# A change to a kernel

A Trainium2 kernel in Tile for eight cores. Each change is traced through the code before it is run; then its result is given, and at the end why.

## The inputs

From the reference program:

~~~python
kernel_name = 'mk_prb_d1_jaxref_r8_9901a1'
~~~

The reference program's inputs, by name, type and shape, before any split over the cores:

~~~text
L0_attn_x: bfloat16 [2, 512, 256]
L0_attn_Wq: bfloat16 [256, 256]
L0_attn_Wk: bfloat16 [256, 64]
L0_attn_Wv: bfloat16 [256, 64]
L0_attn_Wo: bfloat16 [256, 256]
L0_ffn_SU_ug: bfloat16 [256]
L0_ffn_SU_dp: bfloat16 [1024]
L0_ffn_Wscale_ug: bfloat16 [2048]
L0_ffn_Wscale_dp: bfloat16 [256]
L0_ffn_W_up: bfloat16 [1024, 256]
L0_ffn_W_gate: bfloat16 [1024, 256]
L0_ffn_W_down: bfloat16 [256, 1024]
~~~

## The kernel

This version passes the check below. Lines that stand in the diff are not repeated here, as marked.

~~~python
# ... lines 1 to 3 stand in the diff
from concourse.libnrt import PhysicalAddress, get_dma_mask_from_physical, logical_to_physical_core_id
BF = mybir.dt.bfloat16
F32 = mybir.dt.float32
ALU = mybir.AluOpType
ACTF = mybir.ActivationFunctionType
AX = mybir.AxisListType
GROUPS = [list(range(8))]
def input_shard_spec():
    g = ("core_b", "hbm")
    return {
        "L0_attn_x": ("core_a", None, None),
        "L0_ffn_W_up": (g, None),
        "L0_ffn_W_gate": (g, None),
        "L0_ffn_SU_dp": (g,),
    }
def _const_tables():
    bf = ml_dtypes.bfloat16
    p = np.arange(128)
    ident = np.eye(128, dtype=np.float32)
    had = np.array([[(-1.0) ** bin(a & b).count("1") for b in p] for a in p], dtype=np.float32)
# ... lines 24 to 39 stand in the diff
    return es
def kernel(tc, ins, outs):
    nc = tc.nc
    out = outs[0]
# ... lines 44 to 306 stand in the diff
                me = arm.pa.phys
                dst = logical_to_physical_core_id(base, arm.node_id_4)
                pa = PhysicalAddress.from_phys(dst, node_id=arm.node_id_4)
                es = _mask(me, dst, 16)
                mask = sum(1 << e for e in es[:8])
                cc.remote_dma_fused([bass.RemoteDMATransfer(dma_engine_mask=mask, srcs=[fin[:]],
                                     dsts=[bass.Dst(gath[:, rank, :], rid=pa.rid, pnc=pa.pnc, write_sem=s_out.sem)])])
                if rank == 0:
                    cc.wait_inc(s_out, 64, acquire=[gath[:]])
        ov = out[:, :, :].rearrange("b (p i) d -> p b (i d)", i=4)
        nc.sync.dma_start(out=ov, in_=gath[:].rearrange("p (b i) d -> p b (i d)", b=2))
~~~

## The check

Each version is built for the chip and then run in the instruction-level simulator with its race detector on. The run must end, and the outputs must be finite and agree with the reference within bounds. A version can fail by a data race, a semaphore race, a deadlock, NaN or inf, wrong values, a read of memory that it has not written, or a refusal by the build. The simulator fills memory that was never written with NaN and refuses most reads of bytes that still belong to an earlier tile. Tile gives a tile its slot at its first write; tiles of one tag take their slots in the order in which the code first writes them, while other ready work may be reordered; a deadlock over slots is found when the kernel is built.

## Change 1, to the kernel above

~~~diff
--- before.py
+++ after.py
@@ -1,3 +1,4 @@
+from contextlib import ExitStack
 import numpy as np
 import ml_dtypes
 from concourse import bass, mybir
@@ -24,16 +25,35 @@
     sel = np.zeros((128, 4, 32), np.float32)
     for q in p:
         sel[q, :, q % 32] = 1.0
-    common = np.concatenate([ident, had, -had, sel.reshape(128, 128)], axis=1).astype(bf)
-    own = np.zeros((4, 128, 136), np.float32)
+    aug = np.zeros((128, 8), np.float32)
+    aug[:, 0] = p % 32 == 16
+    common = np.concatenate([ident, aug, had, -had, sel.reshape(128, 128)], axis=1).astype(bf)
+    own = np.zeros((4, 128, 640), np.float32)
     h4 = np.array([[(-1.0) ** bin(a & b).count("1") for b in range(4)] for a in range(4)])
     for i in range(4):
         key = (4 * np.arange(32)[None, :] + np.arange(4)[:, None]).reshape(-1)
         tok = 4 * (p % 32) + i
         own[i, :, 0:128] = np.where(key[None, :] > tok[:, None], -1e30, 0.0)
-        own[i, :, 128:132] = h4[i][None, :]
-        own[i, :, 132] = (p % 32 == 16).astype(np.float32)
+        for a in range(4):
+            own[i, :, 128 + 128 * a:256 + 128 * a] = h4[i, a] * ident
     return common, own.astype(bf)
+ORDER = """
+xe1:A xe0:D wtr0:P svT:D xq0:D we0:D xq1:D K0:P K1:P diag0:D Q0:P Q1:P we1:A fold1:P qT3:D kT:A diag1:D suh:G
+A3:P qTr:D m3_1:D svb:P m3_0:D svT2:A A20_2:P wF1:A fold0:P wF0:A dT0:P p3lo:P dT1:P m20_3:D dTe:A m20_2:D
+g1:P g0:P q3lo:D A20_0:P B3_0:P sgh:G th1:A m3_2:D m3_3:D sc1:G sc2:G th0:A h1_1:D e3_1:A e3_0:A u1:P us1:A
+V:P m20_0:D p20hi:P u0:P us0:A gwm:P m20_1:D vaug:A q20hi:D h1_0:D p20lo:P q20lo:D p3hi:P gwe:A B20_2:P
+e20_3:A A1_2:P q3hi:D e20_2:A B20_0:P h_0:D m1_2:D h_1:D B3_2:P e3_2:A A1_0:P e20_0:A dn0:P m1_3:D m1_1:D
+dn1:P e3_3:A m1_0:D p1:P q1:D pe0:A pv20_0:P pv20_3:P pv20_2:P B1:P e20_1:A e1_2:A pv3_0:P pv3_3:P pe1:D
+pv3_1:P pv3_2:P pv20_1:P e1_0:A f20a:D pv1_2:P pv1_0:P e1_1:A send:G e1_3:A pv1_1:P f3a:D pv1_3:P f1a:D
+f20b:P f3b:P f20c:D FX:P f1b:P f3c:D f1c:D FR:P FW:P fin:D
+"""
+BANKS = """
+a1_0:2 a1_1:6 a1_2:6 a1_3:1 a20_0:2 a20_1:0 a20_2:1 a20_3:7 a3_0:0 a3_1:4 a3_2:3 a3_3:5 b1_0:2 b1_1:7 b1_2:6
+b1_3:1 b20_0:5 b20_1:3 b20_2:0 b20_3:2 b3_0:7 b3_1:4 b3_2:4 b3_3:7 dp:2 fp0:6 fp1:2 gp:7 kp:0 n1:2 n20hi:4
+n20lo:5 n3hi:4 n3lo:0 op:1 pg0:1 pg1:6 po0:0 po1:4 pu0:3 pu1:5 pv1:6 pv20:5 pv3:0 qp:1 svp:3 svp2:6 tp1:6
+tp20:5 tp3:0 tw0:4 tw1:2 tx0:0 tx1:1 vp:6
+"""
+NWARM = 9
 def _mask(src, dst, n, skip=0):
     free = get_dma_mask_from_physical(src, dst)
     es = [e for e in range(16) if free >> e & 1]
@@ -44,263 +64,444 @@
     common_np, own_np = _const_tables()
     common_d = nc.inline_tensor(common_np, name="ctab")
     own_d = nc.inline_tensor(own_np, name="otab")
-    pid_sp = nc.sync.partition_id()
-    i_sp = pid_sp & 3
-    pid_pe = nc.tensor.partition_id()
-    i_pe = pid_pe & 3
+    ET = mybir.EngineType
     x_d = ins["L0_attn_x"]
     with (
         tc.sbuf_pool(name="const", bufs=1) as cp,
         tc.sbuf_pool(name="work", bufs=1) as wp,
         tc.sbuf_pool(name="rot", bufs=3) as rp,
-        tc.psum_pool(name="ps", bufs=8) as pp,
+        ExitStack() as stack,
+        tc.manual_schedule(),
     ):
-        def ps(dt=F32):
-            n = 512 if dt == F32 else 1024
-            return pp.tile([128, n], dt, name="ps", tag="ps")
+        order = [e.split(":") for e in ORDER.split()]
+        bank_of = {k: int(v) for k, v in (e.split(":") for e in BANKS.split())}
+        pools = [stack.enter_context(tc.psum_pool(name=f"pb{b}", bufs=1)) for b in range(8)]
+        tiles = {}
+        def T(name, dt=F32):
+            if name not in tiles:
+                b = bank_of[name]
+                tiles[name] = pools[b].tile([128, 512 if dt == F32 else 1024], dt, name=f"pb{b}", tag=f"pb{b}")
+            return tiles[name]
         x_sb = cp.tile([128, 4, 256], BF, name="x_sb")
         xv = x_d[0].rearrange("(p i) d -> p i d", i=4)
+        common = cp.tile([128, 520], BF, name="common")
+        wk_sb = cp.tile([128, 2, 64], BF, name="wk_sb")
+        wq_sb = cp.tile([128, 2, 256], BF, name="wq_sb")
+        own = cp.tile([128, 640], BF, name="own")
+        wv_sb = cp.tile([128, 2, 64], BF, name="wv_sb")
+        up_sb = cp.tile([128, 2, 256], BF, name="up_sb")
+        ga_sb = cp.tile([128, 2, 256], BF, name="ga_sb")
+        sva = cp.tile([6, 128], BF, name="sva")
+        svb = cp.tile([4, 128], BF, name="svb")
+        wd_sb = cp.tile([128, 2, 1024], BF, name="wd_sb")
+        wo_sb = cp.tile([64, 4, 256], BF, name="wo_sb")
+        x_own = cp.tile([128, 256], BF, name="x_own")
+        std = wp.tile([128, 4], F32, name="std")
+        eps = wp.tile([128, 1], F32, name="eps")
+        dmy = wp.tile([128, 8], F32, name="dmy")
+        fill = wp.tile([128, 512], BF, name="fill")
+        wkp = cp.tile([128, 2, 4, 32], BF, name="wkp")
+        wqp = cp.tile([128, 2, 4, 4, 32], BF, name="wqp")
+        nmz = wp.tile([128, 4, 4, 32], BF, name="nmz")
+        vaug = wp.tile([128, 4, 4, 17], BF, name="vaug")
+        gath = wp.tile([128, 8, 256], BF, name="gath")
+        def kxm(w):
+            return w[:, :].rearrange("(c p) n -> p c n", p=128)
         nc.sync.dma_start(out=x_sb[:, 0:2, :], in_=xv[:, 0:2, :])
-        common = cp.tile([128, 512], BF, name="common")
         nc.scalar.dma_start(out=x_sb[:, 2:4, :], in_=xv[:, 2:4, :])
-        nc.scalar.dma_start(out=common[:], in_=common_d[:, :])
-        ident = common[:, 0:128]
-        had = common[:, 128:256]
-        nhad = common[:, 256:384]
-        sel = common[:, 384:512]
-        wk_sb = cp.tile([128, 2, 64], BF, name="wk_sb")
-        nc.sync.dma_start(out=wk_sb[:], in_=ins["L0_attn_Wk"][:, :].rearrange("(c p) n -> p c n", p=128))
-        wq_sb = cp.tile([128, 2, 256], BF, name="wq_sb")
-        nc.sync.dma_start(out=wq_sb[:], in_=ins["L0_attn_Wq"][:, :].rearrange("(c p) n -> p c n", p=128))
-        own = cp.tile([128, 136], BF, name="own")
+        nc.vector.memset(fill[:], 0.0)
+        nc.vector.memset(eps[:], 1e-5)
+        nc.vector.memset(dmy[:], 1.0)
+        nc.scalar.activation(out=dmy[:, 5:6], in_=eps[:], func=ACTF.Sqrt)
+        nc.vector.memset(wkp[:], 0.0)
+        nc.vector.memset(wqp[:], 0.0)
+        nc.vector.memset(nmz[:], 0.0)
+        nc.vector.memset(vaug[:], 1.0)
+        wu = pools[bank_of["tw0"]].tile([128, 512], F32, name="wu", tag=f"pb{bank_of['tw0']}")
+        for k in range(NWARM):
+            nc.tensor.matmul(wu[:], lhsT=fill[:, 0:128], rhs=fill[:], start=True, stop=True)
+        nc.scalar.dma_start(out=common[:, 0:136], in_=common_d[:, 0:136])
+        nc.sync.dma_start(out=wk_sb[:], in_=kxm(ins["L0_attn_Wk"]))
+        nc.scalar.dma_start(out=ga_sb[:], in_=kxm(ins["L0_ffn_W_gate"]))
+        nc.sync.dma_start(out=up_sb[:], in_=kxm(ins["L0_ffn_W_up"]))
+        nc.scalar.dma_start(out=wq_sb[:], in_=kxm(ins["L0_attn_Wq"]))
+        nc.gpsimd.dma_start(out=sva[0:2, :], in_=ins["L0_ffn_SU_ug"][:].rearrange("(c p) -> c p", p=128))
+        nc.gpsimd.dma_start(out=sva[2:4, :], in_=ins["L0_ffn_SU_dp"][:].rearrange("(c p) -> c p", p=128))
+        nc.gpsimd.dma_start(out=sva[4:6, :], in_=ins["L0_ffn_Wscale_dp"][:].rearrange("(c p) -> c p", p=128))
+        nc.gpsimd.memset(gath[:], 0.0)
+        i_ve = nc.vector.partition_id() & 3
+        nc.vector.tensor_copy(out=dmy[:, 4:5], in_=dmy[:, bass.ds(i_ve, 1)])
+        i_sp = nc.sync.partition_id() & 3
         nc.sync.dma_start(out=own[:], in_=own_d[bass.ds(i_sp, 1), :, :].rearrange("o p n -> p (o n)"))
-        mneg = own[:, 0:128]
-        wv_sb = cp.tile([128, 2, 64], BF, name="wv_sb")
-        nc.sync.dma_start(out=wv_sb[:], in_=ins["L0_attn_Wv"][:, :].rearrange("(c p) n -> p c n", p=128))
-        up_sb = cp.tile([128, 2, 256], BF, name="up_sb")
-        nc.scalar.dma_start(out=up_sb[:], in_=ins["L0_ffn_W_up"][:, :].rearrange("(c p) n -> p c n", p=128))
-        ga_sb = cp.tile([128, 2, 256], BF, name="ga_sb")
-        nc.sync.dma_start(out=ga_sb[:], in_=ins["L0_ffn_W_gate"][:, :].rearrange("(c p) n -> p c n", p=128))
-        sv = cp.tile([10, 128], BF, name="sv")
+        nc.sync.dma_start(out=common[:, 136:520], in_=common_d[:, 136:520])
         wsu = ins["L0_ffn_Wscale_ug"][:].rearrange("(u i c p) -> u i c p", u=2, i=4, c=2)
         for u in range(2):
-            nc.sync.dma_start(out=sv[2 * u:2 * u + 2, :], in_=wsu[u, bass.ds(i_sp, 1), :, :].rearrange("i c p -> (i c) p"))
-        nc.sync.dma_start(out=sv[4:6, :], in_=ins["L0_ffn_SU_ug"][:].rearrange("(c p) -> c p", p=128))
-        nc.sync.dma_start(out=sv[6:8, :], in_=ins["L0_ffn_SU_dp"][:].rearrange("(c p) -> c p", p=128))
-        nc.sync.dma_start(out=sv[8:10, :], in_=ins["L0_ffn_Wscale_dp"][:].rearrange("(c p) -> c p", p=128))
-        wd_sb = cp.tile([128, 2, 1024], BF, name="wd_sb")
-        nc.sync.dma_start(out=wd_sb[:], in_=ins["L0_ffn_W_down"][:, :].rearrange("(c p) n -> p c n", p=128))
-        wo_sb = cp.tile([64, 4, 256], BF, name="wo_sb")
+            nc.sync.dma_start(out=svb[2 * u:2 * u + 2, :], in_=wsu[u, bass.ds(i_sp, 1), :, :].rearrange("i c p -> (i c) p"))
+        nc.sync.dma_start(out=wd_sb[:], in_=kxm(ins["L0_ffn_W_down"]))
+        nc.sync.dma_start(out=wv_sb[:], in_=kxm(ins["L0_attn_Wv"]))
         wov = ins["L0_attn_Wo"][:, :].rearrange("(g h d) e -> g d h e", g=4, h=4)
         for g in range(4):
             nc.sync.dma_start(out=wo_sb[16 * g:16 * g + 16], in_=wov[g])
-        wkp = cp.tile([128, 2, 4, 32], BF, name="wkp")
-        wqp = cp.tile([128, 2, 4, 4, 32], BF, name="wqp")
-        nc.gpsimd.memset(wkp[:], 0.0)
-        nc.gpsimd.memset(wqp[:], 0.0)
-        nmz = wp.tile([128, 4, 4, 32], BF, name="nmz")
-        nc.gpsimd.memset(nmz[:], 0.0)
-        vaug = wp.tile([128, 4, 4, 17], BF, name="vaug")
-        nc.gpsimd.memset(vaug[:], 1.0)
+        nc.sync.dma_start(out=x_own[:], in_=xv[:, bass.ds(i_sp, 1), :].rearrange("p o d -> p (o d)"))
+        ident = common[:, 0:128]
+        aug = common[:, 128:129]
+        had = common[:, 136:264]
+        nhad = common[:, 264:392]
+        sel = common[:, 392:520]
+        mneg = own[:, 0:128]
         xn = wp.tile([128, 4, 256], BF, name="xn")
         mv = wp.tile([128, 4, 2], F32, name="mv")
         rstd = wp.tile([128, 4], F32, name="rstd")
-        std = wp.tile([128, 4], F32, name="std")
-        eps = wp.tile([128, 1], F32, name="eps")
-        nc.gpsimd.memset(eps[:], 1e-5)
-        for t in range(4):
+        def bn(t):
             st = rp.tile([128, 6], F32, name="st")
             nc.vector.bn_stats(out=st[:], in_=x_sb[:, t, :])
+            return st
+        def ag(t, st):
             nc.vector.bn_aggr(out=mv[:, t, :], in_=st[:])
-        for hf in range(2):
-            s = slice(2 * hf, 2 * hf + 2)
+        def sq(hf):
+            s = slice(hf, 4, 2)
             nc.scalar.activation(out=std[:, s], in_=mv[:, s, 1], func=ACTF.Sqrt, bias=eps[:, 0:1])
+        def rc(hf):
+            s = slice(hf, 4, 2)
             nc.vector.reciprocal(out=rstd[:, s], in_=std[:, s])
-        for t in range(4):
+        xnT = wp.tile([128, 2, 4, 4, 32], BF, name="xnT")
+        tx = [T("tx0", BF), T("tx1", BF)]
+        def nrm(t):
             nc.vector.tensor_scalar(out=xn[:, t, :], in0=x_sb[:, t, :], scalar1=mv[:, t, 0:1], scalar2=rstd[:, t:t + 1],
                                     op0=ALU.subtract, op1=ALU.mult)
+            for c in range(2):
+                nc.tensor.transpose(tx[c][:, t * 128:(t + 1) * 128], xn[:, t, c * 128:(c + 1) * 128], ident)
+        wT = wp.tile([128, 2, 512], BF, name="wT")
+        def wtr(hc):
+            t = T(f"tw{hc}", BF)
+            for u, w in ((1, ga_sb), (0, up_sb)):
+                for c in range(2):
+                    nc.tensor.transpose(t[:, u * 256 + c * 128:u * 256 + (c + 1) * 128], w[:, c, hc * 128:(hc + 1) * 128], ident)
+        s0, s1 = bn(0), bn(1)
+        ag(0, s0)
+        ag(1, s1)
+        sq(0)
+        s2, s3 = bn(2), bn(3)
+        rc(0)
+        ag(2, s2)
+        ag(3, s3)
+        sq(1)
+        nc.tensor.transpose(T("svp", BF)[:, 0:6], sva[:], ident[0:6, 0:6])
+        nrm(0)
+        nrm(1)
+        wtr(1)
+        rc(1)
+        nrm(2)
+        nrm(3)
+        nc.scalar.activation(out=dmy[:, 6:7], in_=std[:, 3:4], func=ACTF.Exp)
         nc.gpsimd.tensor_copy(out=wkp[:, :, :, 0:16], in_=wk_sb[:].rearrange("p c (g d) -> p c g d", g=4))
         for c in range(2):
             nc.gpsimd.tensor_copy(out=wqp[:, c, :, :, 0:16], in_=wq_sb[:, c, :].rearrange("p (g h d) -> p h g d", g=4, h=4))
-        xnT = wp.tile([128, 2, 4, 4, 32], BF, name="xnT")
-        for c in range(2):
-            tp = ps(BF)
-            for t in range(4):
-                nc.tensor.transpose(tp[:, t * 128:(t + 1) * 128], xn[:, t, c * 128:(c + 1) * 128], ident)
-            src = tp[:, 0:512].rearrange("p (i kb q) -> p i kb q", i=4, kb=4)
-            dst = xnT[:, c].rearrange("p kb i q -> p i kb q")
-            if c == 0:
-                nc.vector.tensor_copy(out=dst, in_=src)
-            else:
-                nc.scalar.copy(out=dst, in_=src)
-        own32 = wp.tile([128, 8], F32, name="own32")
-        nc.vector.tensor_copy(out=own32[:], in_=own[:, 128:136])
-        kT = wp.tile([128, 4, 4, 32], BF, name="kT")
-        kp = ps()
-        for c in range(2):
-            nc.tensor.matmul(kp[:], lhsT=wkp[:, c].rearrange("p g d -> p (g d)"), rhs=xnT[:, c].rearrange("p kb i q -> p (kb i q)"),
-                             start=(c == 0), stop=(c == 1))
-        nc.scalar.activation(out=kT[:].rearrange("p kb i q -> p (kb i q)"), in_=kp[:],
-                             func=ACTF.Identity, scale=0.25, bias=own32[:, 4:5])
-        qT = wp.tile([128, 4, 4, 32], BF, name="qT")
-        qp = ps()
-        qv = qp[:].rearrange("p (j h q) -> p j h q", j=4, h=4)
-        first = True
-        for c in range(2):
-            for h in range(4):
-                nc.tensor.matmul(qv[:, :, h, :], lhsT=wqp[:, c, h].rearrange("p g d -> p (g d)"),
-                                 rhs=xnT[:, c, :, bass.ds(i_pe, 1), :].rearrange("p kb o q -> p kb (o q)"),
-                                 start=first, stop=(c == 1), skip_group_check=True)
-                first = False
-        nc.vector.tensor_copy(out=qT[:].rearrange("p j h q -> p (j h q)"), in_=qp[:])
-        vp = ps()
-        for kb in range(4):
-            for c in range(2):
-                nc.tensor.matmul(vp[:, kb * 64:(kb + 1) * 64], lhsT=xnT[:, c, kb].rearrange("p i q -> p (i q)"),
-                                 rhs=wv_sb[:, c, :], start=(c == 0), stop=(c == 1))
-        nc.scalar.copy(out=vaug[:, :, :, 0:16], in_=vp[:, 0:256].rearrange("p (kb g d) -> p kb g d", kb=4, g=4))
-        svp = ps(BF)
-        nc.tensor.transpose(svp[:, 0:10], sv[:], ident[0:10, 0:10])
-        svT = wp.tile([128, 10], F32, name="svT")
-        nc.vector.tensor_copy(out=svT[:], in_=svp[:, 0:10])
+        svT = wp.tile([128, 6], F32, name="svT")
+        svT2 = wp.tile([128, 4], F32, name="svT2")
+        suh = wp.tile([128, 2], F32, name="suh")
         sgh = wp.tile([128, 2], F32, name="sgh")
         sc = wp.tile([128, 2], F32, name="sc")
-        suh = wp.tile([128, 2], F32, name="suh")
-        wss = wp.tile([128, 2, 4], F32, name="wss")
-        nc.gpsimd.tensor_scalar(out=sgh[:], in0=svT[:, 2:4], scalar1=0.5, scalar2=None, op0=ALU.mult)
-        nc.gpsimd.tensor_mul(out=sc[:], in0=sgh[:], in1=svT[:, 0:2])
-        nc.gpsimd.tensor_mul(out=sc[:], in0=sc[:], in1=svT[:, 6:8])
-        nc.gpsimd.tensor_scalar(out=suh[:], in0=svT[:, 4:6], scalar1=1.0 / 16.0, scalar2=None, op0=ALU.mult)
-        for co in range(2):
-            nc.gpsimd.tensor_scalar(out=wss[:, co, :], in0=own32[:, 0:4], scalar1=svT[:, 8 + co:9 + co], scalar2=None, op0=ALU.mult)
-        diag = wp.tile([128, 2, 4, 128], BF, name="diag")
-        for co in range(2):
-            for a in range(4):
-                nc.gpsimd.tensor_scalar(out=diag[:, co, a, :], in0=ident, scalar1=wss[:, co, a:a + 1], scalar2=None, op0=ALU.mult)
-        wT = wp.tile([128, 2, 512], BF, name="wT")
-        for hc in range(2):
-            tp = ps(BF)
-            for u, w in enumerate((up_sb, ga_sb)):
-                for c in range(2):
-                    nc.tensor.transpose(tp[:, u * 256 + c * 128:u * 256 + (c + 1) * 128], w[:, c, hc * 128:(hc + 1) * 128], ident)
-            nc.vector.tensor_copy(out=wT[:, hc, :], in_=tp[:, 0:512])
+        xq = wp.tile([128, 2, 4, 32], BF, name="xq")
+        kT = wp.tile([128, 4, 4, 32], BF, name="kT")
+        qT = wp.tile([128, 4, 4, 32], BF, name="qT")
+        qTf = qT[:].rearrange("p j h q -> p (j h q)")
+        diag = wp.tile([128, 2, 512], BF, name="diag")
         wF = wp.tile([128, 2, 512], BF, name="wF")
-        for m in range(2):
-            fp = ps()
-            for c in range(2):
-                nc.tensor.matmul(fp[:], lhsT=(nhad if (m and c) else had), rhs=wT[:, c, :], start=(c == 0), stop=(c == 1))
-            nc.scalar.activation(out=wF[:, m, :], in_=fp[:], func=ACTF.Identity, scale=suh[:, m:m + 1])
         dT = wp.tile([128, 2, 256], BF, name="dT")
-        dp = ps()
-        for bc in range(2):
-            for co in range(2):
-                for a in range(4):
-                    nc.tensor.matmul(dp[:, bc * 256 + co * 128:bc * 256 + (co + 1) * 128],
-                                     lhsT=wd_sb[:, co, a * 256 + bc * 128:a * 256 + (bc + 1) * 128], rhs=diag[:, co, a, :],
-                                     start=(a == 0), stop=(a == 3))
-        nc.scalar.copy(out=dT[:].rearrange("p b e -> p (b e)"), in_=dp[:])
         gw = wp.tile([128, 2, 256], BF, name="gw")
-        gp = ps()
-        for m in range(2):
-            for c in range(2):
-                nc.tensor.matmul(gp[:, m * 256:(m + 1) * 256], lhsT=(nhad if (m and c) else had), rhs=dT[:, c, :],
-                                 start=(c == 0), stop=(c == 1))
-        nc.scalar.mul(out=gw[:].rearrange("p b e -> p (b e)"), in_=gp[:], mul=1.0 / 32.0)
+        qa = wp.tile([128, 4, 128], BF, name="qa")
         hT = wp.tile([128, 2, 512], BF, name="hT")
-        def ffn(m):
-            pg, pu = ps(), ps()
-            for u, pt in ((1, pg), (0, pu)):
-                for c in range(2):
-                    nc.tensor.matmul(pt[:], lhsT=wF[:, c, u * 256 + m * 128:u * 256 + (m + 1) * 128],
-                                     rhs=xnT[:, c].rearrange("p kb i q -> p i kb q"), start=(c == 0), stop=(c == 1))
-            th = rp.tile([128, 512], F32, name="th")
-            nc.scalar.activation(out=th[:], in_=pg[:], func=ACTF.Tanh, scale=sgh[:, m:m + 1])
-            h1 = rp.tile([128, 512], F32, name="h1")
-            nc.vector.scalar_tensor_tensor(out=h1[:], in0=th[:], scalar=1.0, in1=pg[:], op0=ALU.add, op1=ALU.mult)
-            nc.vector.scalar_tensor_tensor(out=hT[:, m, :], in0=h1[:], scalar=sc[:, m:m + 1], in1=pu[:], op0=ALU.mult, op1=ALU.mult)
         parts = wp.tile([128, 4, 256], BF, name="parts")
         recv = wp.tile([128, 4, 256], BF, name="recv")
-        gath = wp.tile([128, 8, 256], BF, name="gath")
-        nc.gpsimd.memset(gath[:], 0.0)
-        def ffn_down():
-            for ih in range(2):
-                po = ps()
+        attT = wp.tile([64, 4, 4, 32], BF, name="attT")
+        fin = wp.tile([128, 256], BF, name="fin")
+        def copy(e, out, in_):
+            if e == "A":
+                nc.scalar.copy(out=out, in_=in_)
+            else:
+                nc.vector.tensor_copy(out=out, in_=in_)
+        def scaled(e, out, in_, ap):
+            if e == "A":
+                nc.scalar.activation(out=out, in_=in_, func=ACTF.Identity, scale=ap)
+            else:
+                nc.vector.tensor_scalar(out=out, in0=in_, scalar1=ap, scalar2=None, op0=ALU.mult)
+        OPS = {}
+        def xe(c):
+            src = tx[c][:, 0:512].rearrange("p (i kb q) -> p i kb q", i=4, kb=4)
+            return lambda e: copy(e, xnT[:, c].rearrange("p kb i q -> p i kb q"), src)
+        def kmm(c):
+            return lambda e: nc.tensor.matmul(T("kp")[:], lhsT=wkp[:, c].rearrange("p g d -> p (g d)"),
+                                              rhs=xnT[:, c].rearrange("p kb i q -> p (kb i q)"), start=(c == 0), stop=(c == 1))
+        def qmm(c):
+            def f(e):
+                qv = T("qp")[:].rearrange("p (j h q) -> p j h q", j=4, h=4)
+                for h in range(4):
+                    nc.tensor.matmul(qv[:, :, h, :], lhsT=wqp[:, c, h].rearrange("p g d -> p (g d)"), rhs=xq[:, c],
+                                     start=(c == 0 and h == 0), stop=(c == 1), skip_group_check=True)
+            return f
+        for c in range(2):
+            OPS[f"wtr{c}"] = lambda e, c=c: wtr(c)
+            OPS[f"xe{c}"] = xe(c)
+            OPS[f"xq{c}"] = lambda e, c=c: nc.vector.tensor_copy(
+                out=xq[:, c], in_=xnT[:, c, :, bass.ds(i_ve, 1), :].rearrange("p kb o q -> p kb (o q)"))
+            OPS[f"we{c}"] = lambda e, c=c: copy(e, wT[:, c, :], T(f"tw{c}")[:, 0:512])
+            OPS[f"K{c}"] = kmm(c)
+            OPS[f"Q{c}"] = qmm(c)
+            OPS[f"diag{c}"] = lambda e, c=c: nc.vector.tensor_scalar(
+                out=diag[:, c, :], in0=own[:, 128:640], scalar1=svT[:, 4 + c:5 + c], scalar2=None, op0=ALU.mult)
+        OPS["svT"] = lambda e: copy(e, svT[:], T("svp")[:, 0:6])
+        OPS["suh"] = lambda e: nc.gpsimd.tensor_scalar(out=suh[:], in0=svT[:, 0:2], scalar1=1.0 / 16.0, scalar2=None, op0=ALU.mult)
+        def kT_ev(e):
+            if e == "A":
+                nc.scalar.activation(out=kT[:].rearrange("p kb i q -> p (kb i q)"), in_=T("kp")[:], func=ACTF.Identity, scale=0.25, bias=aug)
+            else:
+                nc.vector.tensor_scalar(out=kT[:].rearrange("p kb i q -> p (kb i q)"), in0=T("kp")[:], scalar1=0.25, scalar2=augf[:, 0:1],
+                                        op0=ALU.mult, op1=ALU.add)
+        OPS["kT"] = kT_ev
+        OPS["qT3"] = lambda e: copy(e, qTf[:, 384:512], T("qp")[:, 384:512])
+        OPS["qTr"] = lambda e: copy(e, qTf[:, 0:384], T("qp")[:, 0:384])
+        def fold(m):
+            def f(e):
+                for c in range(2):
+                    nc.tensor.matmul(T(f"fp{m}")[:], lhsT=(nhad if (m and c) else had), rhs=wT[:, c, :], start=(c == 0), stop=(c == 1))
+            return f
+        def svb_t(e):
+            nc.tensor.transpose(T("svp2", BF)[:, 0:4], svb[:], ident[0:4, 0:4])
+        OPS["svb"] = svb_t
+        OPS["svT2"] = lambda e: copy(e, svT2[:], T("svp2")[:, 0:4])
+        OPS["sgh"] = lambda e: nc.gpsimd.tensor_scalar(out=sgh[:], in0=svT2[:, 2:4], scalar1=0.5, scalar2=None, op0=ALU.mult)
+        OPS["sc1"] = lambda e: nc.gpsimd.tensor_mul(out=sc[:], in0=sgh[:], in1=svT2[:, 0:2])
+        OPS["sc2"] = lambda e: nc.gpsimd.tensor_mul(out=sc[:], in0=sc[:], in1=svT[:, 2:4])
+        def v_mm(e):
+            for kb in range(4):
+                for c in range(2):
+                    nc.tensor.matmul(T("vp")[:, kb * 64:(kb + 1) * 64], lhsT=xnT[:, c, kb].rearrange("p i q -> p (i q)"),
+                                     rhs=wv_sb[:, c, :], start=(c == 0), stop=(c == 1))
+        OPS["V"] = v_mm
+        OPS["vaug"] = lambda e: copy(e, vaug[:, :, :, 0:16], T("vp")[:, 0:256].rearrange("p (kb g d) -> p kb g d", kb=4, g=4))
+        def dT_mm(bc):
+            def f(e):
+                for co in range(2):
+                    for a in range(4):
+                        nc.tensor.matmul(T("dp")[:, bc * 256 + co * 128:bc * 256 + (co + 1) * 128],
+                                         lhsT=wd_sb[:, co, a * 256 + bc * 128:a * 256 + (bc + 1) * 128],
+                                         rhs=diag[:, co, a * 128:(a + 1) * 128], start=(a == 0), stop=(a == 3))
+            return f
+        OPS["dTe"] = lambda e: copy(e, dT[:].rearrange("p b e -> p (b e)"), T("dp")[:])
+        def gw_mm(e):
+            for m in range(2):
+                for c in range(2):
+                    nc.tensor.matmul(T("gp")[:, m * 256:(m + 1) * 256], lhsT=(nhad if (m and c) else had), rhs=dT[:, c, :],
+                                     start=(c == 0), stop=(c == 1))
+        def gw_ev(e):
+            o = gw[:].rearrange("p b e -> p (b e)")
+            if e == "A":
+                nc.scalar.mul(out=o, in_=T("gp")[:], mul=1.0 / 32.0)
+            else:
+                nc.vector.tensor_scalar(out=o, in0=T("gp")[:], scalar1=1.0 / 32.0, scalar2=None, op0=ALU.mult)
+        OPS["gwm"] = gw_mm
+        OPS["gwe"] = gw_ev
+        def a_mm(js, gs):
+            def f(e):
+                nm = "".join(map(str, js))
+                off = 0
+                for j in js:
+                    n = (j + 1) * 128
+                    for g in gs:
+                        r = slice(32 * g, 32 * g + 32)
+                        nc.tensor.matmul(T(f"a{nm}_{g}")[:, off:off + n], lhsT=qT[r, j].rearrange("p h q -> p (h q)"),
+                                         rhs=kT[r, 0:j + 1].rearrange("p kb i q -> p (kb i q)"), start=(off == 0), stop=False, skip_group_check=True)
+                    for g in gs:
+                        r = slice(32 * g, 32 * g + 32)
+                        nc.tensor.matmul(T(f"a{nm}_{g}")[:, off + n - 128:off + n], lhsT=sel[r, :], rhs=mneg[r, :],
+                                         start=False, stop=True, skip_group_check=True)
+                    off += n
+            return f
+        def a_red(js, g):
+            def f(e):
+                nm = "".join(map(str, js))
+                off = 0
+                for j in js:
+                    n = (j + 1) * 128
+                    nc.vector.tensor_reduce(out=nmz[:, j, g, 16:17], in_=T(f"a{nm}_{g}")[:, off:off + n], axis=AX.X, op=ALU.max, negate=True)
+                    off += n
+            return f
+        def jsl(js):
+            return slice(js[-1], js[0] + 1, 2) if len(js) == 2 else slice(js[0], js[0] + 1)
+        def place(js, name, g0=0, g1=4):
+            def f(e):
+                nmp = T(name)
+                for k, j in enumerate(sorted(js)):
+                    nc.tensor.matmul(nmp[32 * g0:32 * g1, k * 128:(k + 1) * 128], lhsT=nmz[:, j, g0:g1].rearrange("p g d -> p (g d)"), rhs=ident,
+                                     start=True, stop=True, skip_group_check=True)
+            return f
+        def qadd(js, name, g0=0, g1=4):
+            def f(e):
+                n = len(js)
+                r = slice(32 * g0, 32 * g1)
+                nc.vector.tensor_tensor(out=qa[r, jsl(js), :], in0=T(name)[r, 0:128 * n].rearrange("p (j n) -> p j n", j=n),
+                                        in1=qT[r, jsl(js)].rearrange("p j h q -> p j (h q)"), op=ALU.add)
+            return f
+        def b_mm(js, gs):
+            def f(e):
+                nm = "".join(map(str, js))
+                off = 0
+                for j in js:
+                    n = (j + 1) * 128
+                    for kb in range(j + 1):
+                        for g in gs:
+                            r = slice(32 * g, 32 * g + 32)
+                            nc.tensor.matmul(T(f"b{nm}_{g}")[:, off + kb * 128:off + (kb + 1) * 128], lhsT=kT[r, kb].rearrange("p i q -> p (i q)"),
+                                             rhs=qa[r, j, :], start=(kb == 0 and off == 0), stop=False, skip_group_check=True)
+                    for g in gs:
+                        r = slice(32 * g, 32 * g + 32)
+                        nc.tensor.matmul(T(f"b{nm}_{g}")[:, off + n - 128:off + n], lhsT=mneg[r, :], rhs=sel[r, :],
+                                         start=False, stop=True, skip_group_check=True)
+                    off += n
+            return f
+        P = {}
+        def b_exp(js, g):
+            def f(e):
+                nm = "".join(map(str, js))
+                n = sum(j + 1 for j in js) * 128
+                P[nm, g] = wp.tile([128, n], BF, name=f"P{nm}_{g}")
+                nc.scalar.activation(out=P[nm, g][:], in_=T(f"b{nm}_{g}")[:, 0:n], func=ACTF.Exp)
+            return f
+        def pvmul(js, g):
+            def f(e):
+                nm = "".join(map(str, js))
+                pv = T("pv" + nm)
+                off = 0
+                for j in js:
+                    o = sorted(js).index(j) * 68 + g * 17
+                    for kb in range(j + 1):
+                        nc.tensor.matmul(pv[:, o:o + 17], lhsT=P[nm, g][:, off + kb * 128:off + (kb + 1) * 128], rhs=vaug[:, kb, g, :],
+                                         start=(kb == 0), stop=(kb == j))
+                    off += (j + 1) * 128
+            return f
+        att = {}
+        def fin_a(js):
+            def f(e):
+                nm = "".join(map(str, js))
+                m = len(js)
+                rec = wp.tile([128, 4 * m], F32, name=f"rec{nm}")
+                pvv = T("pv" + nm)[:, 0:m * 68].rearrange("p (g d) -> p g d", g=4 * m)
+                nc.vector.reciprocal(out=rec[:].unsqueeze(2), in_=pvv[:, :, 16:17])
+                att[nm] = wp.tile([128, 4 * m, 16], BF, name=f"att{nm}")
+                nc.vector.tensor_tensor(out=att[nm][:], in0=pvv[:, :, 0:16], in1=rec[:].unsqueeze(2).broadcast_to([128, 4 * m, 16]), op=ALU.mult)
+            return f
+        def fin_b(js):
+            def f(e):
+                nm = "".join(map(str, js))
+                tp = T("tp" + nm, BF)
+                for k in range(len(js)):
+                    nc.tensor.transpose(tp[0:64, k * 128:(k + 1) * 128], att[nm][:, 4 * k:4 * k + 4].rearrange("p g d -> p (g d)"), ident)
+            return f
+        def fin_c(js):
+            def f(e):
+                nm = "".join(map(str, js))
+                m = len(js)
+                copy(e, attT[:, :, jsl(js), :].rearrange("p h j q -> p j h q"),
+                     T("tp" + nm)[0:64, 0:m * 128].rearrange("p (j h q) -> p j h q", j=m, h=4))
+            return f
+        OPS["A3"] = a_mm([3], (0, 1, 2, 3))
+        for p, nm in ((0, "lo"), (2, "hi")):
+            OPS[f"A20_{p}"] = a_mm([2, 0], (p, p + 1))
+            OPS[f"A1_{p}"] = a_mm([1], (p, p + 1))
+            OPS[f"p3{nm}"] = place([3], f"n3{nm}", p, p + 2)
+            OPS[f"q3{nm}"] = qadd([3], f"n3{nm}", p, p + 2)
+            OPS[f"p20{nm}"] = place([2, 0], f"n20{nm}", p, p + 2)
+            OPS[f"q20{nm}"] = qadd([2, 0], f"n20{nm}", p, p + 2)
+            OPS[f"B3_{p}"] = b_mm([3], (p, p + 1))
+            OPS[f"B20_{p}"] = b_mm([2, 0], (p, p + 1))
+        OPS["p20"] = place([2, 0], "n20")
+        OPS["q20"] = qadd([2, 0], "n20")
+        OPS["p1"] = place([1], "n1")
+        OPS["q1"] = qadd([1], "n1")
+        OPS["B1"] = b_mm([1], (0, 1, 2, 3))
+        for g in range(4):
+            for nm, js in (("3", [3]), ("20", [2, 0]), ("1", [1])):
+                OPS[f"m{nm}_{g}"] = a_red(js, g)
+                OPS[f"e{nm}_{g}"] = b_exp(js, g)
+                OPS[f"pv{nm}_{g}"] = pvmul(js, g)
+        for nm, js in (("3", [3]), ("20", [2, 0]), ("1", [1])):
+            OPS[f"f{nm}a"] = fin_a(js)
+            OPS[f"f{nm}b"] = fin_b(js)
+            OPS[f"f{nm}c"] = fin_c(js)
+        def ffn_mm(m, u):
+            def f(e):
+                for c in range(2):
+                    nc.tensor.matmul(T(f"p{'ug'[u]}{m}")[:], lhsT=wF[:, c, u * 256 + m * 128:u * 256 + (m + 1) * 128],
+                                     rhs=xnT[:, c].rearrange("p kb i q -> p i kb q"), start=(c == 0), stop=(c == 1))
+            return f
+        th = [wp.tile([128, 512], BF, name=f"th{m}") for m in range(2)]
+        us = [wp.tile([128, 512], BF, name=f"us{m}") for m in range(2)]
+        h1 = [wp.tile([128, 512], BF, name=f"h1{m}") for m in range(2)]
+        def down_mm(ih):
+            def f(e):
                 for k in range(2):
                     for m in range(2):
-                        nc.tensor.matmul(po[:, k * 256:(k + 1) * 256], lhsT=hT[:, m, (2 * ih + k) * 128:(2 * ih + k + 1) * 128],
+                        nc.tensor.matmul(T(f"po{ih}")[:, k * 256:(k + 1) * 256], lhsT=hT[:, m, (2 * ih + k) * 128:(2 * ih + k + 1) * 128],
                                          rhs=gw[:, m, :], start=(m == 0), stop=(m == 1))
-                nc.scalar.copy(out=parts[:, 2 * ih:2 * ih + 2, :].rearrange("p k e -> p (k e)"), in_=po[:])
-        attT = wp.tile([64, 4, 4, 32], BF, name="attT")
-        def scores_max(j):
-            n = (j + 1) * 128
-            for g in range(4):
-                r = slice(32 * g, 32 * g + 32)
-                sp = ps()
-                nc.tensor.matmul(sp[:, 0:n], lhsT=qT[r, j].rearrange("p h q -> p (h q)"),
-                                 rhs=kT[r, 0:j + 1].rearrange("p kb i q -> p (kb i q)"), start=True, stop=False, skip_group_check=True)
-                nc.tensor.matmul(sp[:, n - 128:n], lhsT=sel[r, :], rhs=mneg[r, :], start=False, stop=True, skip_group_check=True)
-                nc.vector.tensor_reduce(out=nmz[:, j, g, 16:17], in_=sp[:, 0:n], axis=AX.X, op=ALU.max, negate=True)
-        qa = wp.tile([128, 4, 128], BF, name="qa")
-        def attend(j):
-            n = (j + 1) * 128
-            nmp = ps()
-            nc.tensor.matmul(nmp[:, 0:128], lhsT=nmz[:, j].rearrange("p g d -> p (g d)"), rhs=ident, start=True, stop=True)
-            nc.vector.tensor_tensor(out=qa[:, j, :], in0=nmp[:, 0:128], in1=qT[:, j].rearrange("p h q -> p (h q)"), op=ALU.add)
-            pv = ps()
-            for g in range(4):
-                r = slice(32 * g, 32 * g + 32)
-                sp = ps()
-                for kb in range(j + 1):
-                    nc.tensor.matmul(sp[:, kb * 128:(kb + 1) * 128], lhsT=kT[r, kb].rearrange("p i q -> p (i q)"),
-                                     rhs=qa[r, j, :], start=(kb == 0), stop=False, skip_group_check=True)
-                nc.tensor.matmul(sp[:, n - 128:n], lhsT=mneg[r, :], rhs=sel[r, :], start=False, stop=True, skip_group_check=True)
-                P = rp.tile([128, 512], BF, name="P")
-                nc.scalar.activation(out=P[:, 0:n], in_=sp[:, 0:n], func=ACTF.Exp)
-                for kb in range(j + 1):
-                    nc.tensor.matmul(pv[:, g * 17:(g + 1) * 17], lhsT=P[:, kb * 128:(kb + 1) * 128], rhs=vaug[:, kb, g, :],
-                                     start=(kb == 0), stop=(kb == j))
-            rec = rp.tile([128, 4], F32, name="rec")
-            pvv = pv[:, 0:68].rearrange("p (g d) -> p g d", g=4)
-            nc.vector.reciprocal(out=rec[:].unsqueeze(2), in_=pvv[:, :, 16:17])
-            att = rp.tile([128, 4, 16], BF, name="att")
-            nc.vector.tensor_tensor(out=att[:], in0=pvv[:, :, 0:16], in1=rec[:].unsqueeze(2).broadcast_to([128, 4, 16]), op=ALU.mult)
-            tp = ps(BF)
-            nc.tensor.transpose(tp[0:64, 0:128], att[:].rearrange("p g d -> p (g d)"), ident)
-            nc.vector.tensor_copy(out=attT[:, :, j, :], in_=tp[0:64, 0:128].rearrange("p (h q) -> p h q", h=4))
-        scores_max(3)
-        ffn(0)
-        ffn(1)
-        ffn_down()
+            return f
+        def h_mul(m):
+            def f(e):
+                g = nc.vector if e == "D" else nc.gpsimd
+                g.tensor_tensor(out=hT[:, m, :], in0=h1[m][:], in1=us[m][:], op=ALU.mult)
+            return f
+        for m in range(2):
+            OPS[f"fold{m}"] = fold(m)
+            OPS[f"wF{m}"] = lambda e, m=m: scaled(e, wF[:, m, :], T(f"fp{m}")[:], suh[:, m:m + 1])
+            OPS[f"dT{m}"] = dT_mm(m)
+            OPS[f"g{m}"] = ffn_mm(m, 1)
+            OPS[f"u{m}"] = ffn_mm(m, 0)
+            OPS[f"th{m}"] = lambda e, m=m: nc.scalar.activation(out=th[m][:], in_=T(f"pg{m}")[:], func=ACTF.Tanh, scale=sgh[:, m:m + 1])
+            OPS[f"us{m}"] = lambda e, m=m: scaled(e, us[m][:], T(f"pu{m}")[:], sc[:, m:m + 1])
+            OPS[f"h1_{m}"] = lambda e, m=m: nc.vector.scalar_tensor_tensor(
+                out=h1[m][:], in0=th[m][:], scalar=1.0, in1=T(f"pg{m}")[:], op0=ALU.add, op1=ALU.mult)
+            OPS[f"h_{m}"] = h_mul(m)
+            OPS[f"dn{m}"] = down_mm(m)
+            OPS[f"pe{m}"] = lambda e, m=m: copy(e, parts[:, 2 * m:2 * m + 2, :].rearrange("p k e -> p (k e)"), T(f"po{m}")[:])
+        def f_x(e):
+            nc.tensor.matmul(T("op")[:, 0:256], lhsT=ident, rhs=x_own[:], start=True, stop=False, skip_group_check=True)
+        def f_r(e):
+            for k in range(4):
+                nc.tensor.matmul(T("op")[:, 0:256], lhsT=ident, rhs=recv[:, k, :], start=False, stop=False, skip_group_check=True)
+        def f_w(e):
+            for h in range(4):
+                nc.tensor.matmul(T("op")[:, 0:256], lhsT=attT[:, h].rearrange("p j q -> p (j q)"), rhs=wo_sb[:, h, :], start=False,
+                                 stop=(h == 3), skip_group_check=True)
+        OPS["FX"] = f_x
+        OPS["FR"] = f_r
+        OPS["FW"] = f_w
+        OPS["fin"] = lambda e: copy(e, fin[:], T("op")[:, 0:256])
+        names = [n for n, _ in order]
+        cut = max(names.index(n) for n in ("suh", "sgh", "sc1", "sc2")) + 1
+        for n, e in order[:cut]:
+            OPS[n](e)
         with tc.collective(replica_groups=GROUPS, shared_outs=[recv[:], gath[:]], sems=2) as cc:
             s_ffn, s_out = cc.sems
-            for arm in tc.SwitchCoreId([mybir.EngineType.Pool], n=512):
-                base = arm.logical - arm.logical % 8
-                rank = arm.logical % 8
-                me = arm.pa.phys
-                tr, used = [], 0
-                for k in range(4):
-                    dst = logical_to_physical_core_id(base + rank // 4 * 4 + k, arm.node_id_4)
-                    pa = PhysicalAddress.from_phys(dst, node_id=arm.node_id_4)
-                    es = [e for e in _mask(me, dst, 4) if not used >> e & 1][:4]
-                    assert len(es) == 4
-                    mask = sum(1 << e for e in es)
-                    used |= mask
-                    tr.append(bass.RemoteDMATransfer(dma_engine_mask=mask, srcs=[parts[:, k, :]],
-                                                     dsts=[bass.Dst(recv[:, rank % 4, :], rid=pa.rid, pnc=pa.pnc, write_sem=s_ffn.sem)]))
-                cc.remote_dma_fused(tr)
-            cc.wait_inc(s_ffn, 16, acquire=[recv[:]])
-            attend(3)
-            for j in (2, 1, 0):
-                scores_max(j)
-                attend(j)
-            op = ps()
-            nc.tensor.matmul(op[:, 0:256], lhsT=ident, rhs=x_sb[:, bass.ds(i_pe, 1), :].rearrange("p o n -> p (o n)"), start=True, stop=False)
-            for k in range(4):
-                nc.tensor.matmul(op[:, 0:256], lhsT=ident, rhs=recv[:, k, :], start=False, stop=False)
-            for h in range(4):
-                nc.tensor.matmul(op[:, 0:256], lhsT=attT[:, h].rearrange("p j q -> p (j q)"), rhs=wo_sb[:, h, :], start=False, stop=(h == 3))
-            fin = wp.tile([128, 256], BF, name="fin")
-            nc.vector.tensor_copy(out=fin[:], in_=op[:, 0:256])
+            def send_parts(e):
+                for arm in tc.SwitchCoreId([mybir.EngineType.Pool], n=512):
+                    base = arm.logical - arm.logical % 8
+                    rank = arm.logical % 8
+                    me = arm.pa.phys
+                    tr, used = [], 0
+                    for k in range(4):
+                        dst = logical_to_physical_core_id(base + rank // 4 * 4 + k, arm.node_id_4)
+                        pa = PhysicalAddress.from_phys(dst, node_id=arm.node_id_4)
+                        es = [e for e in _mask(me, dst, 4) if not used >> e & 1][:4]
+                        assert len(es) == 4
+                        mask = sum(1 << e for e in es)
+                        used |= mask
+                        tr.append(bass.RemoteDMATransfer(dma_engine_mask=mask, srcs=[parts[:, k, :]],
+                                                         dsts=[bass.Dst(recv[:, rank % 4, :], rid=pa.rid, pnc=pa.pnc, write_sem=s_ffn.sem)]))
+                    cc.remote_dma_fused(tr)
+                cc.wait_inc(s_ffn, 16, acquire=[recv[:]])
+            OPS["send"] = send_parts
+            for n, e in order[cut:]:
+                OPS[n](e)
             for arm in tc.SwitchCoreId([mybir.EngineType.Pool], n=512):
                 base = arm.logical - arm.logical % 8
                 rank = arm.logical % 8
~~~

### Trace

**Step 1. Inventory of the hunks, in order.**
- Imports: `ExitStack`.
- `_const_tables`: `common` becomes 128+8+128+128+128 = 520 columns. `own` becomes 640 columns (mask, then four `h4[i, a] * ident` blocks). `ORDER`, `BANKS` and `NWARM` are new.
- Pools: the rotating `ps` pool (bufs=8) becomes eight one-slot pools `pb0`..`pb7`. `tc.manual_schedule()` is new.
- Loads: split `common`, `sva` [6,128], `svb` [4,128], `x_own`, more memsets, and warm-up matmuls into `wu` (bank 4).
- Layer norm: `bn`, `ag`, `sq`, `rc`, `nrm`, called by hand and touching `mv`, `std`, `rstd`. The column slices are now `slice(hf, 4, 2)`.
- Op table: projections, folds, scores, exps, PV, finish, FFN.
- Collective: entered after `order[:cut]`, with the send as op `send`.

**Step 2. Constant columns.** `ident` is 0:128, `aug` is 128, `had` is 136:264, `nhad` is 264:392 and `sel` is 392:520. The DMAs cover 0:136 and 136:520. `diag` reads `own[:, 128:640]`, whose block a is `h4[i,a] * ident`, times `svT[:, 4 + c]`. `sva` rows 4:6 hold `Wscale_dp`, so this equals the former `wss` product. `suh` uses rows 0:2 (`SU_ug`) and `sc` uses `svT[:, 2:4]` (`SU_dp`), and both match.

**Step 3. One-slot banks: does any new tile come before the last reader of the old one?**
- Bank 0: tx0 (`xe0`), kp (`kT`), a3_0 (`m3_0`), n3lo (`q3lo`), a20_1 (`m20_1`), b20_2 (`e20_2`), po0 (`pe0`), pv3 (`f3a`), tp3. Each reader precedes the next writer in `ORDER`; for example `q3lo:D A20_0:P`.
- Bank 4: wu, tw0 (`we0`), a3_1 (`m3_1`), b3_1 (`e3_1`), n20hi (`q20hi`), n3hi (`q3hi`), b3_2 (`e3_2`), po1. All are in order.
- Bank 6: svp2, fp0, pg1 (`h1_1`), vp (`vaug`), a1_2 (`m1_2`), a1_1 (`m1_1`), b1_2 (`e1_2`), pv1 (`f1a`), tp1. All are in order.
- Bank 1: tx1, qp (`qTr`), a20_2 (`m20_2`), pg0 (`h1_0`), a1_3 (`m1_3`), b1_3 (`e1_3`), op.
- Bank 2: tw1, fp1, dp (`dTe`), a20_0, b20_3, a1_0, n1 (`q1`), b1_0.
- Banks 3, 5 and 7 read the same way.

No slot cycle appears.

**Step 4. Written-bits in the shared banks.** In `a_mm([2, 0], ...)` the first matmul has off=0 and start=True over 384 columns. The j=0 block lands at 384:512 with start=False. The Trainium skill's PSUM page says the first flag clears the bits of the whole bank for the quadrants written, so the later columns overwrite. The mask then adds on 256:384 and 384:512. `b_mm` follows the same pattern. `place` for `n20hi` writes partitions 64:128 and `qadd` reads only those. In `pvmul` each 17-column group finishes before the next begins. These values are sound.

**Step 5. Layer norm, run by hand.** The helpers are

`s = slice(hf, 4, 2)` / `nc.scalar.activation(out=std[:, s], in_=mv[:, s, 1], ...)`

and `rc`, which has the same slice. hf=0 means columns 0 and 2; hf=1 means columns 1 and 3. The old code used `slice(2 * hf, 2 * hf + 2)`, which is 0,1 and then 2,3.

The call order is:
1. `s0, s1 = bn(0), bn(1)`; `ag(0, s0)`; `ag(1, s1)`. `mv` rows 0 and 1 are written.
2. `sq(0)` reads `mv[:, 0, 1]` and `mv[:, 2, 1]`.
3. `s2, s3 = bn(2), bn(3)`; `rc(0)` writes `rstd` 0 and 2 from `std` 0 and 2.
4. `ag(2, s2)`, `ag(3, s3)`: `mv` rows 2 and 3 are first written here.
5. `sq(1)` writes `std` 1 and 3.
6. `nrm(0)`, `nrm(1)`, then `wtr(1)`, then `rc(1)`, `nrm(2)`, `nrm(3)`.

Does anything write `mv[:, 2, :]` before item 2? `mv` has no memset and its only writer is `ag`. The read in `sq(0)` precedes `ag(2, s2)` in program order, so the later write is ordered after it as a write-after-read, and dependency tracking cannot turn it round. Column 2 is therefore never-written memory at that read.

**Step 6. The second half of the same fault.** `nrm(1)` takes `scalar2=rstd[:, 1:2]`. The only writer of `rstd` column 1 is `rc(1)`, which stands after `wtr(1)` and so after `nrm(1)`. No memset covers `rstd`. This is a second never-written read, on VectorE.

Could the values come out right by chance? No. The fill is NaN, so with the reads let through `std[:, 2]`, `rstd[:, 2]`, `xn[:, 1, :]` and `xn[:, 2, :]` would all become NaN, and the projections would spread it. Nothing recomputes `rstd[:, 2]`, because `rc(1)` covers only 1 and 3.

**Step 7. Could a build refusal come sooner?** `kT_ev` names `augf`, which is undefined, but only in its else branch; `ORDER` says `kT:A`. With e="A" the bias is `aug`, a bf16 [128,1] operand, where an fp32 copy was used before. The ScalarE page allows a per-partition pointer bias; the Trainium skill does not say that bf16 is barred there. A small risk remains. `p1`, `h_mul` and `scaled` use no Pool operand in PSUM. `qadd` has one PSUM input and one SBUF input. The DVE dynamic slices use `i_ve`, a VectorE register.

**Step 8. PV and finish.** `P[nm, g]` is created by `e..` before the matching `pv..` in every case, for instance `e20_1:A` before `pv20_1:P`. The `pv20` offsets are j=0 at 0 and j=2 at 68, as `fin_a` and `fin_b` expect. `jsl([2, 0])` is `slice(0, 3, 2)`, which is right here, since both columns are written in one op.

**Step 9. Collective.** The cut falls after `sc2:G`. `pe0` and `pe1` stand before `send:G`, and `FR` stands after `wait_inc(s_ffn, 16, acquire=[recv[:]])`. The zeroing of `gath` precedes the collective. No new semaphore use is seen.

**Step 10. Weighing.** The fault in steps 5 and 6 is met on every schedule and near the start of the kernel. Its first event is the ScalarE read of `mv[:, 2, 1]` before `ag(2, s2)`. The forecast is a read of never-written memory, with NaN on the way as the nearest alternative and a refusal of the bf16 bias as a distant one.

Verdict before the run: it reads memory that it has not written, or goes out of bounds (chance of passing: 2 in 100).

### Result

The version read memory that it had not written, or went out of bounds.

~~~text
concourse.bass_interp.WorkerFailure: Worker process crashed during simulation: 1 (exit code 1), 2 (exit code 1), 3 (exit code 1), 4 (exit code 1), 5 (exit code 1), 6 (exit code 1), 7 (exit code 1), 8 (exit code 1)
Worker 1 raised RuntimeError: Attempt to read data for sbuf tensor mv_197 (id: 29) accessed memory that's partially uninitialized
(The other workers' errors are in this exception's `raised`, and on stderr.)
~~~

## Trying a fix

Steps 5 and 6 found this fault: `mv_197` in Worker 1's message is the `mv` tile that `sq(0)` reads too early. Both `slice(hf, 4, 2)` lines must become adjacent pairs, because the statistics are finished in pairs; changing only `sq` would leave `rstd` column 1 late.

~~~diff
--- before.py
+++ after.py
@@ -160,8 +160,8 @@
             nc.vector.bn_aggr(out=mv[:, t, :], in_=st[:])
         def sq(hf):
-            s = slice(hf, 4, 2)
+            s = slice(2 * hf, 2 * hf + 2)
             nc.scalar.activation(out=std[:, s], in_=mv[:, s, 1], func=ACTF.Sqrt, bias=eps[:, 0:1])
         def rc(hf):
-            s = slice(hf, 4, 2)
+            s = slice(2 * hf, 2 * hf + 2)
             nc.vector.reciprocal(out=rstd[:, s], in_=std[:, s])
         xnT = wp.tile([128, 2, 4, 4, 32], BF, name="xnT")
~~~

`sq(0)` and `rc(0)` now handle columns 0 and 1, both ready before `nrm(0)` and `nrm(1)`; the second pair is ready before `nrm(2)`. The patch adds no tile or instruction. The crash came early, so later parts are untested in the simulator: the bf16 bias `aug`, the one-slot banks and the send. The bank order and the offsets hold when traced, so a pass is likely. Chance of passing: 90 in 100.

The patched version passed the check.

The pass confirms that the two slices close both early reads, of `mv` and of `rstd`, and that the new banks, the bf16 bias and the send pass in the simulator; the patched version was not run on a chip. The patch cures the fault and gives up nothing of the split: each half still starts once its own pair is aggregated. Neither of the two changed lines was run alone.

## Why change 1 failed

The deciding rule is in the check's statement: bytes must be written before the first read. The order of the calls in the code fixes which comes first, since a later write can only be placed after an earlier read. Before change 1 all four aggregations ran in one loop ahead of either square root, and both reciprocals ahead of any normalisation, so any split of the columns was safe.

A chip would be harmed too (not run): by the code, `std[:, 2]` would come from leftover SBUF bytes, `rc(0)` would invert it into `rstd[:, 2]`, and nothing recomputes it.

The trace in hindsight. Step 5 decided it, by running the calls with hf=0 and hf=1. Step 6's second fault was real in the failing version, but the message stops at `mv` and does not show it; in the patched version `rc(0)` writes columns 0 and 1 before `nrm(1)`. Step 7's doubt about the bf16 `aug` bias is settled for the build and simulator by the pass, not for a chip. Step 3 closed banks 3, 5 and 7 without listing their tiles; the build, which finds a deadlock over slots, bears that out.

To carry over. When a change splits one pass over a tile into parts, write out for each part the columns its slice selects and compare them with those the calls before it wrote and those the calls after it read.
